# A change to a kernel

A Trainium2 kernel in raw Bass. Each change is traced through the code before it is run; then its result is given, and at the end why.

## The inputs

From the reference program:

~~~python
kernel_name = 'mk_vit_tower_cls_d1_tok_img1024_r4_31c033'
~~~

The reference program's inputs, by name, type and shape:

~~~text
x: float32 [64, 3, 96, 96]
cls_tok: float32 [1, 1, 256]
L0_tok_W: float32 [256, 768]
L0_tok_b: float32 [256]
L0_tok_pos_embd: float32 [1, 36, 256]
L0_attn_Wq: float32 [256, 256]
L0_attn_Wk: float32 [256, 256]
L0_attn_Wv: float32 [256, 256]
L0_attn_Wo: float32 [256, 256]
L0_ffn_gate_w: float32 [16, 256]
L0_ffn_gate_bias: float32 [16]
L0_ffn_w1: float32 [16, 128, 256]
L0_ffn_w2: float32 [16, 256, 128]
L0_ffn_w3: float32 [16, 128, 256]
L0_ffn_ws1: float32 [128, 256]
L0_ffn_ws2: float32 [256, 128]
L0_ffn_ws3: float32 [128, 256]
~~~

## The kernel

This version passes the check below. Parts that the changes do not touch are left out, as marked.

~~~python
from contextlib import ExitStack
import numpy as np
import concourse.bass as bass
from concourse import mybir
ALU = mybir.AluOpType
ACT = mybir.ActivationFunctionType
AX = mybir.AxisListType
F32 = mybir.dt.float32
F32R = mybir.dt.float32r
BF16 = mybir.dt.bfloat16
P = 128
B, N, D = 64, 37, 256
HEADS, HD = 16, 16
PC = 6
E, TOPK = 16, 4
GROUPS, TOPG = 4, 2
ITERS = 8
IMGS = B // ITERS
TOK = IMGS * N
TILES = -(-TOK // P)
ROWS = [min(P, TOK - P * t) for t in range(TILES)]
PAIRS = IMGS // 2
HG = 8
NE = E + 1
# ... lines 25 to 33 stand in the diff
        def sb(name, shape, dt=F32):
            return ctx.enter_context(nc.sbuf_tensor(name, shape, dt))
        wp_s = sb("wp_s", [P, PC, D])
        tab = sb("tab", [P, TILES, D])
        w_s = sb("w_s", [P, 4, 2, D])
        gate_s = sb("gate_s", [P, 2, E])
        gb_s = sb("gb_s", [P, TILES, E])
        wexp_h = sb("wexp_h", [P, NE, 6, P], F32R)
        wexp_l = sb("wexp_l", [P, NE, 6, P], F32R)
        id_s = sb("id_s", [P, P])
        idb_s = sb("idb_s", [P, N], BF16)
        causal_s = sb("causal_s", [P, HG, N], BF16)
        hmask_s = sb("hmask_s", [P, HG])
        vmask_s = sb("vmask_s", [2 * N, D])
        below_s = sb("below_s", [P, E, E])
        half_s = sb("half_s", [P, 1])
        eps_s = sb("eps_s", [P, 1])
        shared_s = sb("shared_s", [P, 1])
        x_s = sb("x_s", [P, PC, TOK])
        h_nat = sb("h_nat", [P, TILES, D])
        xn = sb("xn", [P, TILES, D])
# ... lines 55 to 61 stand in the diff
        rstd = sb("rstd", [P, 2, TILES])
        qT = sb("qT", [P, 2, IMGS, N])
        kT = sb("kT", [P, 2, IMGS, N])
        oT = qT[:].rearrange("p g m t -> p g (m t)")
# ... lines 66 to 68 left out
        ecmp = work[:, 0:2 * TILES * E * E].rearrange("p (s t e f) -> p s t e f", s=2, t=TILES, e=E)
        causal_f = work[:, 0:HG * N].rearrange("p (h k) -> p h k", h=HG)
# ... lines 71 to 73 left out
        bdv = sb("bdv", [2 * N, IMGS, D])
# ... lines 75 to 78 left out
        lg = sb("lg", [P, TILES, E])
        lg1 = sb("lg1", [P, TILES, E])
        sc = sb("sc", [P, TILES, E])
        biased = sb("biased", [P, TILES, E])
        gmax = sb("gmax", [P, TILES, GROUPS])
        gcmp = sb("gcmp", [P, 2, TILES, GROUPS, GROUPS])
        grank = sb("grank", [P, TILES, GROUPS])
        keep = sb("keep", [P, TILES, GROUPS])
        kneg = sb("kneg", [P, TILES, GROUPS])
        sm = sb("sm", [P, TILES, E])
        rank = sb("rank", [P, TILES, E])
        comb = sb("comb", [P, TILES, E])
        combT = sb("combT", [E, TOK])
# ... lines 92 to 95 left out
        g_h = sb("g_h", [P, 2, TOK], F32R)
        g_l = sb("g_l", [P, 2, TOK], F32R)
        yo = sb("yo", [P, 2, TOK])
        front = [ctx.enter_context(nc.psum_tensor(f"front{b}", [P, 512], F32)) for b in range(4)]
# ... lines 100 to 122 stand in the diff
            before = 0
            for name, n in FILL.items():
                if name == slot:
                    return range(before - 1, before - 1 + n)
                before += n
# ... lines 128 to 158 stand in the diff
            pool.memset(eps_s[:], EPS).then_inc(S["init"], 1)
            pool.memset(shared_s[:], 0.5).then_inc(S["init"], 1)
# ... lines 161 to 172 stand in the diff
                if j is not None:
                    for k in passes(slot):
                        if k + 1 < NE:
                            weigh(j, k + 1)
# ... lines 177 to 210 stand in the diff
                        split_weights(range(4 * p, min(4 * p + 4, NE)))
                    if p < PAIRS:
                        if p + 1 < PAIRS:
# ... lines 214 to 220 stand in the diff
                    experts(j, f"att{p}b")
                experts(j, "wo")
                rstds(i, 1, "h2_agg", "h2_var", "h2_rstd")
                for slot in ("norm2", "turn2", "route0", "route1", "route2"):
                    experts(j, slot)
            iteration(0, None)
            with pool.Fori(1, ITERS) as i:
                iteration(i, i - 1)
            for slot in FILL:
                experts(ITERS - 1, slot)
        @block.scalar
        def _(act):
            act.dma_start(x_s[:], xT[0]).then_inc(S["x_in"], 16)
            def experts(j, slot):
# ... lines 235 to 283 stand in the diff
                                ACT.Copy).then_inc(S["pt_ok"], 1)
                    experts(j, f"att{p}b")
# ... lines 286 to 310 stand in the diff
            with act.Fori(1, ITERS - 1) as i:
                iteration(i, i - 1, True)
            iteration(ITERS - 1, ITERS - 2, False)
            for slot in FILL:
                experts(ITERS - 1, slot)
            act.wait_ge(S["yo_ok"], ITERS)
            act.dma_start(out[:, :, (ITERS - 1) * TOK:ITERS * TOK], yo[:]).then_inc(S["stored"], 16)
            act.wait_ge(S["stored"], 16 * ITERS)
        @block.vector
        def _(dve):
# ... lines 321 to 393 stand in the diff
                        hmask_s[:, None, :, None].to_broadcast([P, 2, HG, N]),
                        ALU.mult).then_inc(S["bdk0"], 1)
                heads_apart(0)
# ... lines 397 to 411 stand in the diff
                                front[g][0:SPAN, 0:HG * N].rearrange("p (h k) -> p h k", h=HG),
                                nmax[0:SPAN, p % 2, HG * g:HG * g + HG, None].to_broadcast([SPAN, HG, N]), ALU.add)
                        a.then_inc(S["s_sub"], 1)
                        if p + 1 < PAIRS:
# ... lines 416 to 479 stand in the diff
                iteration(i, i - 1)
            for slot in FILL:
# ... lines 482 to 487 stand in the diff
                pe.matmul(o, stat_h, mov_h, start=first, stop=False)
                pe.matmul(o, stat_h, mov_l, start=False, stop=False)
# ... lines 490 to 504 stand in the diff
                m.then_inc(S["y_ps"], 1)
            def experts(j, slot):
                if j is None:
# ... lines 508 to 566 stand in the diff
                                pe.matmul(o, idb_s[:], causal_s[:].rearrange("k h q -> k (h q)"),
                                          start=True, stop=False)
                                m = pe.matmul(o, qT[:, g, 2 * p + im], bdk[:, g, im], start=False, stop=True)
                        m.then_inc(S["s_ps"], 1)
# ... lines 571 to 581 stand in the diff
                                m = pe.transpose(front[2 + hf][0:2 * N, P * c:P * c + SPAN],
                                                 ex[0:SPAN, q % 2, h:h + 2].rearrange("p h k -> p (h k)"),
                                                 id_s[0:SPAN, 0:SPAN])
# ... lines 585 to 592 stand in the diff
                                    m = pe.matmul(front[2][32 * c:32 * c + 32, col:col + N],
                                                  bdv[:, 2 * q + im, P * hf + 32 * c:P * hf + 32 * c + 32],
# ... lines 595 to 634 stand in the diff
    def rows(a):
        return np.ascontiguousarray(a.reshape(-1, P, a.shape[-1]).transpose(1, 0, 2))
    def tiled(a):
        full = np.zeros((TILES * P, a.shape[-1]), a.dtype)
# ... lines 639 to 641 left out
    G = x.shape[-1] // 16
    patches = x.reshape(B, 3, G, 16, G, 16).transpose(1, 3, 5, 0, 2, 4).reshape(PC * P, B, G * G)
    xT = np.zeros((PC * P, B, N), x.dtype)
    xT[:, :, 1:] = patches
    xT = xT.reshape(PC, P, ITERS, TOK).transpose(2, 1, 0, 3)
    pos = np.concatenate([inp["cls_tok"][0], inp["L0_tok_pos_embd"][0]])
    bias = np.zeros((N, D), x.dtype)
    bias[1:] = inp["L0_tok_b"]
    wqkvo = np.stack([rows(inp["L0_attn_" + n]) for n in ("Wq", "Wk", "Wv", "Wo")], axis=1)
# ... lines 651 to 653 left out
    up = np.stack([w1, w3], axis=1).reshape(NE, 2, P, 2, P).transpose(4, 0, 1, 3, 2).reshape(P, NE, 4, P)
    down = w2.transpose(2, 0, 1).reshape(P, NE, 2, P)
    ch = np.arange(D)
    causal = np.where(np.arange(N)[None, :] > np.arange(P)[:, None], NEG, 0.0)
    causal[N:] = 0.0
    return {
        "xT": xT, "wpT": rows(inp["L0_tok_W"].T), "pos": tiled(np.tile(pos, (IMGS, 1))),
        "bias": tiled(np.tile(bias, (IMGS, 1))), "wqkvo": wqkvo, "gateT": rows(inp["L0_ffn_gate_w"].T),
        "gbias": np.broadcast_to(inp["L0_ffn_gate_bias"], (P, TILES, E)), "wexp": np.concatenate([up, down], axis=2),
        "ident": np.eye(P, dtype=np.float32),
        "causal": np.repeat(causal[:, None], HG, axis=1).astype(np.float32),
        "hmask": (np.arange(P)[:, None] // HD == np.arange(HG)).astype(np.float32),
        "vmask": (np.arange(2 * N)[:, None] // N == ch // HD % 2).astype(np.float32),
        "below": np.broadcast_to(np.tri(E, k=-1, dtype=np.float32), (P, E, E)),
    }
def kernel(**inputs):
# ... lines 670 to 674 left out
    for name, a in laid.items():
        a = np.ascontiguousarray(a)
        arrays[f"in_{name}_dram"] = a
        args.append(nc.dram_tensor(f"in_{name}_dram", a.shape, mybir.dt.from_np(a.dtype), kind="ExternalInput").ap())
    args.append(nc.dram_tensor("out_dram", (P, 2, B * N), F32, kind="ExternalOutput").ap())
    args.append(nc.dram_tensor("token_weights", (ITERS, E, TOK), F32, kind="Internal").ap())
# ... lines 681 to 683 left out
    return np.ascontiguousarray(got.transpose(2, 1, 0)).reshape(B, N, D)
~~~

## The check

Each version is built for the chip and then run in the instruction-level simulator with its race detector on. The run must end, and the outputs must be finite and agree with the reference within bounds. A version can fail by a data race, a semaphore race, a deadlock, NaN or inf, wrong values, a read of memory that it has not written, or a refusal by the build. The simulator fills memory that was never written with NaN and refuses most reads of bytes that still belong to an earlier tile. The race detector takes semaphore waits and drains, with what follows from them, as order. Queue order serves between TensorE's matmuls and transposes, except in the row-tile case below; on another engine it does not order a compute instruction's write after an earlier compute instruction's read, whatever the distance. It also counts as data races, when nothing orders them, two engines on one PSUM bank and 32-partition quadrant, reads included; two matmuls from different row tiles of one tiling mode into one bank and quadrant; and two Pool instructions in which different Q7 cores both read or both write the same 16 partitions, the cores being counted from each operand's start partition. A wait on an engine's compute instruction covers its earlier compute instructions. Most reads of SBUF or PSUM bytes last written under another tensor's name are refused, padding included.

## Change 1, to the kernel above

~~~diff
--- before.py
+++ after.py
@@ -25,9 +25,9 @@
 EPS = 1e-5
 NEG = -1e30
 SPAN = 64 + N
-FILL = {"start": 1, "patch": 1, "norm1": 1, "turn1": 1, "v": 1, "att0a": 1, "att1a": 1, "att1b": 1, "att2a": 1,
-        "att2b": 1, "att3a": 1, "att3b": 1, "att4a": 1, "wo": 1, "norm2": 1, "turn2": 1, "route0": 1, "route1": 1,
-        "route2": 1}
+FILL = {"start": 1, "norm1": 1, "turn1": 1, "v": 1, "att0a": 1, "att1a": 1, "att1b": 1, "att2a": 1, "att2b": 1,
+        "att3a": 1, "att3b": 1, "att4a": 1, "att4b": 1, "wo": 1, "norm2": 1, "turn2": 1,
+        "route0": 1, "route1": 1, "route2": 1}
 assert sum(FILL.values()) == NE + 2
 def build(nc, xT, wpT, pos, bias, wqkvo, gateT, gbias, wexp, ident, causal, hmask, vmask, below, out, comb_dram):
     with ExitStack() as ctx:
@@ -55,7 +55,7 @@
         h2 = sb("h2", [P, TILES, D])
         hnT = h2[:].rearrange("p t d -> p (t d)")[:, 0:2 * TOK].rearrange("p (c t) -> p c t", c=2)
         tT = sb("tT", [P, 4, TOK])
-        hdup = tT[:].rearrange("p a t -> p (a t)").rearrange("p (c m r t) -> p c m r t", c=2, r=2, t=N)
+        v_sb = tT[:].rearrange("p a t -> p (a t)")[0:2 * N, 0:PAIRS * D].rearrange("p (m d) -> p m d", d=D)
         st = sb("st", [P, 2, TILES, 6])
         mv = sb("mv", [P, 2, TILES, 2])
         ve = sb("ve", [P, 2, TILES])
@@ -100,23 +100,20 @@
         ps_h1, ps_h3, ps_y0, ps_y1 = (ctx.enter_context(nc.psum_tensor(n, [P, 512], F32))
                                       for n in ("ps_h1", "ps_h3", "ps_y0", "ps_y1"))
         names = """x_in w_in raw_in0 raw_in1 raw_h raw_l tab_sum init
-        dup_ok patched h_ok h_stat h_agg h_var h_rstd xn_ok xT_ps hnT_ok qk_ps qk_ok v_ps bdv_ok
+        wp_in table_in v_ok v_in patched h_ok h_stat h_agg h_var h_rstd xn_ok xT_ps hnT_ok qk_ps qk_ok v_ps bdv_ok
         bdk0 bdk1 s_ps s_max s_sub s_exp s_sum s_inv s_norm pt_ps pt_ok o_ps o_ok
         wo_ps h2_ok h2_stat h2_agg h2_var h2_rstd x2_ok t2_ps t2_ok xh_ok xl_ok h2T_ok lg_ps lg_exp
         route_step comb_ok ct_ps ct_ok cb_stored cb_in0 cb_in1
         up_ps th_ok s1_ok u_ok g_ok gh_ok gl_ok y_ps yo_ok yo_free stored""".split()
         S = {n: ctx.enter_context(nc.semaphore(n)) for n in names}
         block = ctx.enter_context(nc.Block())
-        CONST_LOADS = 11
+        TABLE_LOADS = 3
+        CONST_LOADS = 7
         INITS = 10
         ROUTE_STEPS = 18
+        PATCH_BANKS = (2, 3, 0)
         def tile(t):
             return slice(P * t, P * t + ROWS[t])
-        def wait(eng, name, value):
-            if not (isinstance(value, int) and value <= 0):
-                eng.wait_ge(S[name], value)
-        def settled(eng):
-            eng.wait_ge(S["w_in"], 16 * CONST_LOADS)
         def parity(buf, i):
             return buf[:, bass.ds(i % 2, 1)].rearrange("p b c t -> p (b c) t")
         def passes(slot):
@@ -128,31 +125,34 @@
             return range(0)
         @block.sync
         def _(sp):
-            for dst, src in ((wp_s[:], wpT), (tab[:], pos), (h2[:], bias), (id_s[:], ident), (w_s[:], wqkvo),
-                             (causal_f, causal), (hmask_s[:], hmask), (vmask_s[:], vmask), (gate_s[:], gateT),
+            sp.dma_start(wp_s[:], wpT).then_inc(S["wp_in"], 16)
+            for dst, src in ((tab[:], pos), (h2[:], bias), (id_s[:], ident)):
+                sp.dma_start(dst, src).then_inc(S["table_in"], 16)
+            for dst, src in ((w_s[:], wqkvo), (causal_f, causal), (hmask_s[:], hmask), (vmask_s[:], vmask), (gate_s[:], gateT),
                              (gb_s[:], gbias), (below_s[:], below)):
                 sp.dma_start(dst, src).then_inc(S["w_in"], 16)
             for e in range(NE):
-                wait(sp, "raw_l", e - 1)
+                if e >= 2:
+                    sp.wait_ge(S["raw_l"], e - 1)
                 sp.dma_start(raw[:, e % 2], wexp[:, e]).then_inc(S[f"raw_in{e % 2}"], 16)
-            def weights_rows(i):
-                wait(sp, "ct_ok", i + 1)
+            def weights_rows(i, first):
+                sp.wait_ge(S["ct_ok"], i + 1)
                 sp.dma_start(comb_dram[bass.ds(i, 1)].rearrange("i e t -> (i e) t"), combT[:]) \
                     .then_inc(S["cb_stored"], 16)
-                wait(sp, "cb_stored", (i + 1) * 16)
+                sp.wait_ge(S["cb_stored"], (i + 1) * 16)
                 for q in range(E // 2):
                     if q >= 2:
-                        wait(sp, "g_ok", i * NE + 2 * q - 1)
-                    else:
-                        wait(sp, "g_ok", (i - 1) * NE + NE - 2 + 2 * q)
+                        sp.wait_ge(S["g_ok"], i * NE + 2 * q - 1)
+                    elif not first:
+                        sp.wait_ge(S["g_ok"], (i - 1) * NE + NE - 2 + 2 * q)
                     src = comb_dram[bass.ds(i, 1), 2 * q:2 * q + 2].rearrange("i e t -> i (e t)")
                     sp.dma_start(cb[:, q % 2].rearrange("p e t -> p (e t)"), src.to_broadcast([P, 2 * TOK])) \
                         .then_inc(S[f"cb_in{q % 2}"], 16)
-            weights_rows(0)
+            weights_rows(0, True)
             with sp.Fori(1, ITERS) as i:
-                weights_rows(i)
+                weights_rows(i, False)
             for slot in range(2):
-                wait(sp, f"cb_in{slot}", 16 * ITERS * E // 4)
+                sp.wait_ge(S[f"cb_in{slot}"], 16 * ITERS * E // 4)
         @block.gpsimd
         def _(pool):
             pool.memset(half_s[:], -0.5).then_inc(S["init"], 1)
@@ -161,12 +161,12 @@
             pool.wait_ge(S["init"], INITS)
             pool.wait_ge(S["w_in"], 16 * CONST_LOADS)
             def weigh(j, k):
-                wait(pool, "u_ok", j * NE + k + 1)
+                pool.wait_ge(S["u_ok"], j * NE + k + 1)
                 if k >= 1:
                     q = (k - 1) // 2
-                    wait(pool, f"cb_in{q % 2}", 16 * (j * (E // 4) + q // 2 + 1))
+                    pool.wait_ge(S[f"cb_in{q % 2}"], 16 * (j * (E // 4) + q // 2 + 1))
                 if k >= 1:
-                    wait(pool, "gl_ok", j * NE + k)
+                    pool.wait_ge(S["gl_ok"], j * NE + k)
                 weights = cb[:, (k - 1) // 2 % 2, (k - 1) % 2] if k else shared_s[:].to_broadcast([P, TOK])
                 pool.tensor_tensor(gs, us, weights, ALU.mult).then_inc(S["g_ok"], 1)
             def experts(j, slot):
@@ -177,34 +177,38 @@
             def rstds(i, which, agg, var, done):
                 for t in range(TILES):
                     r = ROWS[t]
-                    wait(pool, agg, i * TILES + t + 1)
+                    pool.wait_ge(S[agg], i * TILES + t + 1)
                     pool.tensor_tensor(ve[0:r, which, t:t + 1], mv[0:r, which, t, 1:2], eps_s[0:r],
                                        ALU.add).then_inc(S[var], 1)
-                    wait(pool, var, i * TILES + t + 1)
+                    pool.wait_ge(S[var], i * TILES + t + 1)
                     pool.tensor_tensor(rstd[0:r, which, t:t + 1], ve[0:r, which, t:t + 1], half_s[0:r],
                                        ALU.pow).then_inc(S[done], 1)
             def split_weights(es):
                 for e in es:
-                    wait(pool, "raw_h", e + 1)
+                    pool.wait_ge(S["raw_h"], e + 1)
                     pool.tensor_tensor(wexp_l[:, e], raw[:, e % 2], wexp_h[:, e].bitcast(F32),
                                        ALU.subtract).then_inc(S["raw_l"], 1)
             def iteration(i, j):
                 experts(j, "start")
-                experts(j, "patch")
                 rstds(i, 0, "h_agg", "h_var", "h_rstd")
                 for slot in ("norm1", "turn1"):
                     experts(j, slot)
                 def heads_apart(p):
                     if p == 0:
-                        wait(pool, "qk_ok", i * 4 + 4)
+                        pool.wait_ge(S["qk_ok"], i * 4 + 4)
                     else:
-                        wait(pool, "s_ps", i * PAIRS + p)
+                        pool.wait_ge(S["s_ps"], i * PAIRS + p)
                     pool.tensor_tensor(
                         bdk[:, 1].rearrange("p m (h k) -> p m h k", h=HG),
                         kT[:, 1, 2 * p:2 * p + 2, None, :].to_broadcast([P, 2, HG, N]),
                         hmask_s[:, None, :, None].to_broadcast([P, 2, HG, N]),
                         ALU.mult).then_inc(S["bdk1"], 1)
                 heads_apart(0)
+                pool.wait_ge(S["v_in"], (i + 1) * 64)
+                for m in range(0, IMGS, 2):
+                    pool.tensor_tensor(bdv[:, m:m + 2], bdv[:, m:m + 2],
+                                       vmask_s[:, None, :].to_broadcast([2 * N, 2, D]),
+                                       ALU.mult).then_inc(S["bdv_ok"], 1)
                 experts(j, "v")
                 for p in range(PAIRS + 1):
                     if j is None:
@@ -214,7 +218,7 @@
                             heads_apart(p + 1)
                     experts(j, f"att{p}a")
                     if p < PAIRS:
-                        wait(pool, "s_inv", i * PAIRS + p + 1)
+                        pool.wait_ge(S["s_inv"], i * PAIRS + p + 1)
                         pool.tensor_tensor(ex[0:SPAN, p % 2], ex[0:SPAN, p % 2],
                                            rinv[0:SPAN, p % 2, :, None].to_broadcast([SPAN, HEADS, N]),
                                            ALU.mult).then_inc(S["s_norm"], 1)
@@ -235,49 +239,57 @@
                 if j is not None:
                     for k in passes(slot):
                         if 0 <= k < NE:
-                            wait(act, "g_ok", j * NE + k + 1)
+                            act.wait_ge(S["g_ok"], j * NE + k + 1)
                             if k >= 2:
-                                wait(act, "y_ps", j * NE + k - 1)
+                                act.wait_ge(S["y_ps"], j * NE + k - 1)
                             act.activation(g_h[:, k % 2], gs, ACT.Copy).then_inc(S["gh_ok"], 1)
                         if k + 1 < NE:
-                            wait(act, "up_ps", j * NE + k + 2)
+                            act.wait_ge(S["up_ps"], j * NE + k + 2)
                             if k >= 0:
-                                wait(act, "s1_ok", j * NE + k + 1)
+                                act.wait_ge(S["s1_ok"], j * NE + k + 1)
                             act.activation(th, ps_h1[:, 0:TOK], ACT.Tanh, scale=0.5).then_inc(S["th_ok"], 1)
             def split_weights(es):
                 for e in es:
                     act.wait_ge(S[f"raw_in{e % 2}"], 16 * (e // 2 + 1))
                     act.activation(wexp_h[:, e], raw[:, e % 2], ACT.Copy).then_inc(S["raw_h"], 1)
             def iteration(i, j, more):
+                if more:
+                    act.wait_ge(S["patched"], (i + 1) * TILES)
+                    act.dma_start(x_s[:], xT[bass.ds(i + 1, 1)].rearrange("i p c t -> p (i c) t")) \
+                        .then_inc(S["x_in"], 16)
                 experts(j, "start")
-                experts(j, "patch")
                 experts(j, "norm1")
                 for t in range(TILES):
-                    wait(act, "xT_ps", i * TILES + t + 1)
+                    act.wait_ge(S["xT_ps"], i * TILES + t + 1)
                     act.activation(hnT[:, :, tile(t)],
                                    front[2 + t % 2][:, 0:2 * P].rearrange("p (c t) -> p c t", c=2)[:, :, 0:ROWS[t]],
                                    ACT.Copy).then_inc(S["hnT_ok"], 1)
-                if more:
-                    act.dma_start(x_s[:], xT[bass.ds(i + 1, 1)].rearrange("i p c t -> p (i c) t")) \
-                        .then_inc(S["x_in"], 16)
                 experts(j, "turn1")
                 for n in range(4):
                     g, is_k = divmod(n, 2)
-                    wait(act, "qk_ps", i * 4 + n + 1)
+                    act.wait_ge(S["qk_ps"], i * 4 + n + 1)
                     act.activation((kT if is_k else qT)[:, g], front[n][:, 0:TOK].rearrange("p (m t) -> p m t", t=N),
                                    ACT.Copy, scale=1.0 if is_k else HD ** -0.5).then_inc(S["qk_ok"], 1)
+                for p in range(PAIRS):
+                    act.wait_ge(S["v_ps"], i * PAIRS + p + 1)
+                    act.activation(v_sb[:, p], front[p][0:2 * N, 0:D], ACT.Copy).then_inc(S["v_ok"], 1)
+                act.wait_ge(S["v_ok"], (i + 1) * PAIRS)
+                for r in range(2):
+                    for im in range(2):
+                        act.dma_start(bdv[N * r:N * r + N].rearrange("t (p m) d -> t p m d", m=2)[:, :, im],
+                                      v_sb[N * im:N * im + N]).then_inc(S["v_in"], 16)
                 experts(j, "v")
                 for p in range(PAIRS + 1):
                     if j is None:
                         split_weights(range(4 * p, min(4 * p + 4, NE)))
                     if p < PAIRS:
-                        wait(act, "s_sub", i * PAIRS + p + 1)
+                        act.wait_ge(S["s_sub"], i * PAIRS + p + 1)
                         act.activation(ex[0:SPAN, p % 2], ex[0:SPAN, p % 2], ACT.Exp).then_inc(S["s_exp"], 1)
                     experts(j, f"att{p}a")
                     if p >= 1:
                         q = p - 1
                         for hf in range(2):
-                            wait(act, "pt_ps", (i * PAIRS + q) * 2 + hf + 1)
+                            act.wait_ge(S["pt_ps"], (i * PAIRS + q) * 2 + hf + 1)
                             act.activation(
                                 ptT[:, 4 * hf:4 * hf + 4],
                                 front[2 + hf][0:2 * N, :].rearrange("p (c m t) -> p c m t", c=4, m=2)[:, :, :, 0:N],
@@ -286,25 +298,25 @@
                 experts(j, "wo")
                 experts(j, "norm2")
                 for t in range(TILES):
-                    wait(act, "t2_ps", i * TILES + t + 1)
+                    act.wait_ge(S["t2_ps"], i * TILES + t + 1)
                     act.activation(tT[:, :, tile(t)],
                                    front[2 + t % 2][:].rearrange("p (c t) -> p c t", c=4)[:, :, 0:ROWS[t]],
                                    ACT.Copy).then_inc(S["t2_ok"], 1)
-                settled(act)
-                wait(act, "t2_ok", (i + 1) * TILES)
+                act.wait_ge(S["w_in"], 16 * CONST_LOADS)
+                act.wait_ge(S["t2_ok"], (i + 1) * TILES)
                 act.activation(parity(x_h, i), tT[:, 2:4], ACT.Copy).then_inc(S["xh_ok"], 1)
                 experts(j, "turn2")
-                wait(act, "lg_ps", i + 1)
+                act.wait_ge(S["lg_ps"], i + 1)
                 act.activation(lg[:], front[0][:, 0:TILES * E].rearrange("p (t e) -> p t e", e=E), ACT.Exp,
                                scale=-1.0).then_inc(S["lg_exp"], 1)
                 for slot in ("route0", "route1", "route2"):
                     experts(j, slot)
                 if j is not None:
-                    wait(act, "yo_ok", j + 1)
+                    act.wait_ge(S["yo_ok"], j + 1)
                     act.dma_start(out[:, :, bass.ds(j * TOK, TOK)], yo[:]).then_inc(S["stored"], 16)
-                    wait(act, "stored", (j + 1) * 16)
+                    act.wait_ge(S["stored"], (j + 1) * 16)
                     act.sem_inc(S["yo_free"], 1)
-                wait(act, "ct_ps", i + 1)
+                act.wait_ge(S["ct_ps"], i + 1)
                 act.activation(combT[:], front[1][0:E, 0:TOK], ACT.Copy).then_inc(S["ct_ok"], 1)
             act.sem_inc(S["yo_free"], 1)
             iteration(0, None, True)
@@ -321,73 +333,64 @@
             for b in front:
                 dve.memset(b[:], 0.0).then_inc(S["init"], 1)
             dve.memset(xn[:], 0.0).then_inc(S["init"], 1)
+            dve.wait_ge(S["table_in"], 16 * TABLE_LOADS)
+            dve.tensor_tensor(tab[:], tab[:], h2[:], ALU.add).then_inc(S["tab_sum"], 1)
             dve.wait_ge(S["w_in"], 16 * CONST_LOADS)
             dve.tensor_copy(idb_s[:], id_s[:, 0:N]).then_inc(S["init"], 1)
             dve.tensor_copy(causal_s[:], causal_f).then_inc(S["init"], 1)
-            dve.tensor_tensor(tab[:], tab[:], h2[:], ALU.add).then_inc(S["tab_sum"], 1)
             dve.wait_ge(S["tab_sum"], 1)
             def experts(j, slot):
                 if j is None:
                     return
                 for k in passes(slot):
                     if 0 <= k < NE:
-                        wait(dve, "gh_ok", j * NE + k + 1)
+                        dve.wait_ge(S["gh_ok"], j * NE + k + 1)
                         if k >= 2:
-                            wait(dve, "y_ps", j * NE + k - 1)
+                            dve.wait_ge(S["y_ps"], j * NE + k - 1)
                         dve.tensor_tensor(g_l[:, k % 2], gs, g_h[:, k % 2].bitcast(F32),
                                           ALU.subtract).then_inc(S["gl_ok"], 1)
                     if k + 1 < NE:
-                        wait(dve, "th_ok", j * NE + k + 2)
+                        dve.wait_ge(S["th_ok"], j * NE + k + 2)
                         dve.scalar_tensor_tensor(s1, th, 1.0, ps_h1[:, 0:TOK], ALU.add,
                                                  ALU.mult).then_inc(S["s1_ok"], 1)
-                        wait(dve, "s1_ok", j * NE + k + 2)
+                        dve.wait_ge(S["s1_ok"], j * NE + k + 2)
                         if k >= 0:
-                            wait(dve, "g_ok", j * NE + k + 1)
+                            dve.wait_ge(S["g_ok"], j * NE + k + 1)
                         dve.tensor_tensor(us, s1, ps_h3[:, 0:TOK],
                                           ALU.mult).then_inc(S["u_ok"], 1)
                 if slot == "route2":
-                    wait(dve, "y_ps", (j + 1) * NE)
-                    wait(dve, "yo_free", j + 1)
+                    dve.wait_ge(S["y_ps"], (j + 1) * NE)
+                    dve.wait_ge(S["yo_free"], j + 1)
                     res = parity(h2T, j)
                     dve.tensor_tensor(yo[:, 0], ps_y0[:, 0:TOK], res[:, 0], ALU.add)
                     dve.tensor_tensor(yo[:, 1], ps_y1[:, 0:TOK], res[:, 1], ALU.add).then_inc(S["yo_ok"], 1)
             def iteration(i, j):
-                def layernorm(which, ps, other, res, pre, done, gap):
+                def layernorm(which, banks, ps, other, res, pre, done):
                     for t in range(TILES):
                         r = ROWS[t]
-                        if t == 2 and gap:
-                            experts(j, gap)
-                        wait(dve, ps, i * TILES + t + 1)
-                        dve.tensor_tensor(res[0:r, t], front[t % 2][0:r, 0:D], other[0:r, t],
+                        dve.wait_ge(S[ps], i * TILES + t + 1)
+                        dve.tensor_tensor(res[0:r, t], front[banks[t]][0:r, 0:D], other[0:r, t],
                                           ALU.add).then_inc(S[pre + "_ok"], 1)
-                        wait(dve, pre + "_ok", i * TILES + t + 1)
+                        dve.wait_ge(S[pre + "_ok"], i * TILES + t + 1)
                         dve.bn_stats(st[0:r, which, t], res[0:r, t]).then_inc(S[pre + "_stat"], 1)
-                        settled(dve)
-                        wait(dve, pre + "_stat", i * TILES + t + 1)
+                        dve.wait_ge(S["w_in"], 16 * CONST_LOADS)
+                        dve.wait_ge(S[pre + "_stat"], i * TILES + t + 1)
                         dve.bn_aggr(mv[0:r, which, t], st[0:r, which, t]).then_inc(S[pre + "_agg"], 1)
                     for t in range(TILES):
                         r = ROWS[t]
-                        wait(dve, pre + "_agg", i * TILES + t + 1)
-                        wait(dve, pre + "_rstd", i * TILES + t + 1)
+                        dve.wait_ge(S[pre + "_agg"], i * TILES + t + 1)
+                        dve.wait_ge(S[pre + "_rstd"], i * TILES + t + 1)
                         dve.tensor_scalar(xn[0:r, t], res[0:r, t], mv[0:r, which, t, 0:1],
                                           rstd[0:r, which, t:t + 1], ALU.subtract, ALU.mult).then_inc(S[done], 1)
                 experts(j, "start")
-                layernorm(0, "patched", tab, h_nat, "h", "xn_ok", "patch")
+                layernorm(0, PATCH_BANKS, "patched", tab, h_nat, "h", "xn_ok")
                 experts(j, "norm1")
                 experts(j, "turn1")
-                wait(dve, "hnT_ok", (i + 1) * TILES)
-                for c in range(2):
-                    dve.tensor_copy(hdup[:, c], hnT[:, c].rearrange("p (m t) -> p m t", t=N)[:, :, None, :]
-                                    .to_broadcast([P, IMGS, 2, N])).then_inc(S["dup_ok"], 1)
-                for m in range(IMGS):
-                    wait(dve, "v_ps", i * IMGS + m + 1)
-                    dve.tensor_tensor(bdv[:, m], front[m % 4][0:2 * N, 0:D], vmask_s[:],
-                                      ALU.mult).then_inc(S["bdv_ok"], 1)
                 def heads_apart(p):
                     if p == 0:
-                        wait(dve, "qk_ok", i * 4 + 4)
+                        dve.wait_ge(S["qk_ok"], i * 4 + 4)
                     if p >= 1:
-                        wait(dve, "s_ps", i * PAIRS + p)
+                        dve.wait_ge(S["s_ps"], i * PAIRS + p)
                     dve.tensor_tensor(
                         bdk[:, 0].rearrange("p m (h k) -> p m h k", h=HG),
                         kT[:, 0, 2 * p:2 * p + 2, None, :].to_broadcast([P, 2, HG, N]),
@@ -397,15 +400,15 @@
                 experts(j, "v")
                 for p in range(PAIRS + 1):
                     if p < PAIRS:
-                        wait(dve, "s_ps", i * PAIRS + p + 1)
+                        dve.wait_ge(S["s_ps"], i * PAIRS + p + 1)
                         for g in range(2):
                             a = dve.tensor_reduce(nmax[0:SPAN, p % 2, HG * g:HG * g + HG],
                                                   front[g][0:SPAN, 0:HG * N].rearrange("p (h k) -> p h k", h=HG),
                                                   AX.X, ALU.max, negate=True)
                         a.then_inc(S["s_max"], 1)
-                        wait(dve, "s_max", i * PAIRS + p + 1)
+                        dve.wait_ge(S["s_max"], i * PAIRS + p + 1)
                         if p >= 2:
-                            wait(dve, "pt_ps", (i * PAIRS + p - 1) * 2)
+                            dve.wait_ge(S["pt_ps"], (i * PAIRS + p - 1) * 2)
                         for g in range(2):
                             a = dve.tensor_tensor(
                                 ex[0:SPAN, p % 2, HG * g:HG * g + HG],
@@ -416,64 +419,80 @@
                             heads_apart(p + 1)
                     experts(j, f"att{p}a")
                     if p < PAIRS:
-                        wait(dve, "s_exp", i * PAIRS + p + 1)
+                        dve.wait_ge(S["s_exp"], i * PAIRS + p + 1)
                         dve.tensor_reduce(rsum[0:SPAN, p % 2], ex[0:SPAN, p % 2], AX.X,
                                           ALU.add).then_inc(S["s_sum"], 1)
-                        wait(dve, "s_sum", i * PAIRS + p + 1)
+                        dve.wait_ge(S["s_sum"], i * PAIRS + p + 1)
                         dve.reciprocal(rinv[0:SPAN, p % 2], rsum[0:SPAN, p % 2]).then_inc(S["s_inv"], 1)
                     experts(j, f"att{p}b")
                     if p >= 1:
                         q = p - 1
-                        wait(dve, "o_ps", i * PAIRS + q + 1)
+                        dve.wait_ge(S["o_ps"], i * PAIRS + q + 1)
                         dve.tensor_copy(oT[:, :, 2 * N * q:2 * N * (q + 1)],
                                         front[2][:, 0:4 * N].rearrange("p (g t) -> p g t", g=2)) \
                             .then_inc(S["o_ok"], 1)
                 experts(j, "wo")
-                layernorm(1, "wo_ps", h_nat, h2, "h2", "x2_ok", None)
+                layernorm(1, (0, 1, 0), "wo_ps", h_nat, h2, "h2", "x2_ok")
                 experts(j, "norm2")
-                settled(dve)
-                wait(dve, "t2_ok", (i + 1) * TILES)
+                dve.wait_ge(S["w_in"], 16 * CONST_LOADS)
+                dve.wait_ge(S["t2_ok"], (i + 1) * TILES)
                 dve.tensor_copy(parity(h2T, i), tT[:, 0:2]).then_inc(S["h2T_ok"], 1)
-                wait(dve, "xh_ok", i + 1)
+                dve.wait_ge(S["xh_ok"], i + 1)
                 dve.tensor_tensor(parity(x_l, i), tT[:, 2:4], parity(x_h, i).bitcast(F32),
                                   ALU.subtract).then_inc(S["xl_ok"], 1)
                 experts(j, "turn2")
-                steps = 0
-                def step(ins):
-                    nonlocal steps
-                    steps += 1
-                    ins.then_inc(S["route_step"], 1)
-                    wait(dve, "route_step", i * ROUTE_STEPS + steps)
-                wait(dve, "lg_exp", i + 1)
-                step(dve.tensor_scalar(lg1[:], lg[:], 1.0, None, ALU.add))
-                step(dve.reciprocal(sc[:], lg1[:]))
-                step(dve.tensor_tensor(biased[:], sc[:], gb_s[:], ALU.add))
+                r = i * ROUTE_STEPS
+                dve.wait_ge(S["lg_exp"], i + 1)
+                dve.tensor_scalar(lg1[:], lg[:], 1.0, None, ALU.add).then_inc(S["route_step"], 1)
+                dve.wait_ge(S["route_step"], r + 1)
+                dve.reciprocal(sc[:], lg1[:]).then_inc(S["route_step"], 1)
+                dve.wait_ge(S["route_step"], r + 2)
+                dve.tensor_tensor(biased[:], sc[:], gb_s[:], ALU.add).then_inc(S["route_step"], 1)
+                dve.wait_ge(S["route_step"], r + 3)
                 by_group = biased[:].rearrange("p t (g k) -> p (t g) k", g=GROUPS)
-                step(dve.tensor_reduce(gmax[:].rearrange("p t g -> p (t g)"), by_group, AX.X, ALU.max))
-                def ranks(val, n, gt, eq, res):
-                    mine = val[:, :, :, None].to_broadcast([P, TILES, n, n])
-                    other = val[:, :, None, :].to_broadcast([P, TILES, n, n])
-                    lower = below_s[:, None, 0:n, 0:n].to_broadcast([P, TILES, n, n])
-                    dve.tensor_tensor(gt, other, mine, ALU.is_gt)
-                    step(dve.tensor_tensor(eq, other, mine, ALU.is_equal))
-                    step(dve.tensor_tensor(eq, eq, lower, ALU.mult))
-                    step(dve.tensor_tensor(gt, gt, eq, ALU.add))
-                    step(dve.tensor_reduce(res, gt, AX.X, ALU.add))
-                ranks(gmax, GROUPS, gcmp[:, 0], gcmp[:, 1], grank[:])
+                dve.tensor_reduce(gmax[:].rearrange("p t g -> p (t g)"), by_group, AX.X, ALU.max).then_inc(S["route_step"], 1)
+                dve.wait_ge(S["route_step"], r + 4)
+                mine = gmax[:, :, :, None].to_broadcast([P, TILES, GROUPS, GROUPS])
+                other = gmax[:, :, None, :].to_broadcast([P, TILES, GROUPS, GROUPS])
+                lower = below_s[:, None, 0:GROUPS, 0:GROUPS].to_broadcast([P, TILES, GROUPS, GROUPS])
+                dve.tensor_tensor(gcmp[:, 0], other, mine, ALU.is_gt)
+                dve.tensor_tensor(gcmp[:, 1], other, mine, ALU.is_equal).then_inc(S["route_step"], 1)
+                dve.wait_ge(S["route_step"], r + 5)
+                dve.tensor_tensor(gcmp[:, 1], gcmp[:, 1], lower, ALU.mult).then_inc(S["route_step"], 1)
+                dve.wait_ge(S["route_step"], r + 6)
+                dve.tensor_tensor(gcmp[:, 0], gcmp[:, 0], gcmp[:, 1], ALU.add).then_inc(S["route_step"], 1)
+                dve.wait_ge(S["route_step"], r + 7)
+                dve.tensor_reduce(grank[:], gcmp[:, 0], AX.X, ALU.add).then_inc(S["route_step"], 1)
+                dve.wait_ge(S["route_step"], r + 8)
                 experts(j, "route0")
-                step(dve.tensor_scalar(keep[:], grank[:], float(TOPG), None, ALU.is_lt))
-                step(dve.tensor_scalar(kneg[:], keep[:], -1.0, -NEG, ALU.add, ALU.mult))
+                dve.tensor_scalar(keep[:], grank[:], float(TOPG), None, ALU.is_lt).then_inc(S["route_step"], 1)
+                dve.wait_ge(S["route_step"], r + 9)
+                dve.tensor_scalar(kneg[:], keep[:], -1.0, -NEG, ALU.add, ALU.mult).then_inc(S["route_step"], 1)
+                dve.wait_ge(S["route_step"], r + 10)
                 masked = sm[:].rearrange("p t (g k) -> p (t g) k", g=GROUPS)
                 shape = [P, TILES * GROUPS, E // GROUPS]
-                step(dve.tensor_tensor(masked, by_group,
-                                       keep[:].rearrange("p t g -> p (t g)")[:, :, None].to_broadcast(shape), ALU.mult))
-                step(dve.tensor_tensor(masked, masked,
-                                       kneg[:].rearrange("p t g -> p (t g)")[:, :, None].to_broadcast(shape), ALU.add))
+                dve.tensor_tensor(masked, by_group,
+                                  keep[:].rearrange("p t g -> p (t g)")[:, :, None].to_broadcast(shape), ALU.mult).then_inc(S["route_step"], 1)
+                dve.wait_ge(S["route_step"], r + 11)
+                dve.tensor_tensor(masked, masked,
+                                  kneg[:].rearrange("p t g -> p (t g)")[:, :, None].to_broadcast(shape), ALU.add).then_inc(S["route_step"], 1)
+                dve.wait_ge(S["route_step"], r + 12)
                 experts(j, "route1")
-                ranks(sm, E, ecmp[:, 0], ecmp[:, 1], rank[:])
-                step(dve.tensor_scalar(rank[:], rank[:], float(TOPK), 0.5, ALU.is_lt, ALU.mult))
-                step(dve.tensor_tensor(comb[:], rank[:], sc[:], ALU.mult))
-                assert steps == ROUTE_STEPS
+                mine = sm[:, :, :, None].to_broadcast([P, TILES, E, E])
+                other = sm[:, :, None, :].to_broadcast([P, TILES, E, E])
+                lower = below_s[:, None, 0:E, 0:E].to_broadcast([P, TILES, E, E])
+                dve.tensor_tensor(ecmp[:, 0], other, mine, ALU.is_gt)
+                dve.tensor_tensor(ecmp[:, 1], other, mine, ALU.is_equal).then_inc(S["route_step"], 1)
+                dve.wait_ge(S["route_step"], r + 13)
+                dve.tensor_tensor(ecmp[:, 1], ecmp[:, 1], lower, ALU.mult).then_inc(S["route_step"], 1)
+                dve.wait_ge(S["route_step"], r + 14)
+                dve.tensor_tensor(ecmp[:, 0], ecmp[:, 0], ecmp[:, 1], ALU.add).then_inc(S["route_step"], 1)
+                dve.wait_ge(S["route_step"], r + 15)
+                dve.tensor_reduce(rank[:], ecmp[:, 0], AX.X, ALU.add).then_inc(S["route_step"], 1)
+                dve.wait_ge(S["route_step"], r + 16)
+                dve.tensor_scalar(rank[:], rank[:], float(TOPK), 0.5, ALU.is_lt, ALU.mult).then_inc(S["route_step"], 1)
+                dve.wait_ge(S["route_step"], r + 17)
+                dve.tensor_tensor(comb[:], rank[:], sc[:], ALU.mult).then_inc(S["route_step"], 1)
                 experts(j, "route2")
             iteration(0, None)
             with dve.Fori(1, ITERS) as i:
@@ -482,6 +501,16 @@
                 experts(ITERS - 1, slot)
         @block.tensor
         def _(pe):
+            def patch(t):
+                for c in range(PC):
+                    m = pe.matmul(front[PATCH_BANKS[t]][0:ROWS[t], 0:D], x_s[:, c, tile(t)], wp_s[:, c],
+                                  start=(c == 0), stop=(c == PC - 1))
+                m.then_inc(S["patched"], 1)
+            pe.wait_ge(S["init"], 5)
+            pe.wait_ge(S["x_in"], 16)
+            pe.wait_ge(S["wp_in"], 16)
+            for t in range(TILES):
+                patch(t)
             pe.wait_ge(S["w_in"], 16 * CONST_LOADS)
             pe.wait_ge(S["init"], INITS)
             def split_product(o, stat_h, stat_l, mov_h, mov_l, first, last):
@@ -490,15 +519,17 @@
                 return pe.matmul(o, stat_l, mov_h, start=False, stop=last)
             def up(j, k):
                 for w, o in ((0, ps_h1), (1, ps_h3)):
-                    if k >= 1:
-                        wait(pe, "u_ok" if w else "s1_ok", j * NE + k)
+                    if k >= 1 and w == 0:
+                        pe.wait_ge(S["s1_ok"], j * NE + k)
+                    if k >= 1 and w == 1:
+                        pe.wait_ge(S["u_ok"], j * NE + k)
                     for d in range(2):
                         c = 2 * w + d
                         m = split_product(o[:, 0:TOK], wexp_h[:, k, c], wexp_l[:, k, c],
                                           parity(x_h, j)[:, d], parity(x_l, j)[:, d], d == 0, d == 1)
                 m.then_inc(S["up_ps"], 1)
             def down(j, k):
-                wait(pe, "gl_ok", j * NE + k + 1)
+                pe.wait_ge(S["gl_ok"], j * NE + k + 1)
                 for d, o in ((0, ps_y0), (1, ps_y1)):
                     m = split_product(o[:, 0:TOK], wexp_h[:, k, 4 + d], wexp_l[:, k, 4 + d],
                                       g_h[:, k % 2], g_l[:, k % 2], k == 0, k == NE - 1)
@@ -508,59 +539,46 @@
                     return
                 for k in passes(slot):
                     if k == -1:
-                        wait(pe, "xl_ok", j + 1)
+                        pe.wait_ge(S["xl_ok"], j + 1)
                     if k + 1 < NE:
                         up(j, k + 1)
                     if 1 <= k <= NE:
                         down(j, k - 1)
-            def iteration(i, j):
+            def iteration(i, j, more):
                 experts(j, "start")
-                wait(pe, "x_in", i * 16 + 16)
-                for t in range(TILES):
-                    if t == 1:
-                        wait(pe, "ct_ok", i)
-                    if t == 2:
-                        experts(j, "patch")
-                        wait(pe, "h_ok", i * TILES + t - 1)
-                    for c in range(PC):
-                        m = pe.matmul(front[t % 2][0:ROWS[t], 0:D], x_s[:, c, tile(t)], wp_s[:, c],
-                                      start=(c == 0), stop=(c == PC - 1))
-                    m.then_inc(S["patched"], 1)
                 experts(j, "norm1")
                 for t in range(TILES):
-                    wait(pe, "xn_ok", i * TILES + t + 1)
+                    pe.wait_ge(S["xn_ok"], i * TILES + t + 1)
                     if t >= 2:
-                        wait(pe, "hnT_ok", i * TILES + t - 1)
+                        pe.wait_ge(S["hnT_ok"], i * TILES + t - 1)
                     for c in range(2):
                         m = pe.transpose(front[2 + t % 2][:, P * c:P * c + P], xn[:, t, P * c:P * c + P], id_s[:])
                     m.then_inc(S["xT_ps"], 1)
                 experts(j, "turn1")
-                wait(pe, "hnT_ok", (i + 1) * TILES)
+                pe.wait_ge(S["hnT_ok"], (i + 1) * TILES)
                 for n in range(4):
                     g, is_k = divmod(n, 2)
+                    if n == 1 and j is not None:
+                        pe.wait_ge(S["ct_ok"], i)
                     for c in range(2):
                         m = pe.matmul(front[n][:, 0:TOK], w_s[:, is_k, c, P * g:P * g + P], hnT[:, c],
                                       start=(c == 0), stop=(c == 1))
                     m.then_inc(S["qk_ps"], 1)
-                wait(pe, "dup_ok", (i + 1) * 2)
-                for im in range(IMGS):
-                    if im < 4:
-                        wait(pe, "qk_ok", i * 4 + im + 1)
-                    else:
-                        wait(pe, "bdv_ok", i * IMGS + im - 3)
+                for p in range(PAIRS):
+                    pe.wait_ge(S["qk_ok"], i * 4 + p + 1)
                     for c in range(2):
-                        m = pe.matmul(front[im % 4][0:2 * N, 0:D], hdup[:, c, im].rearrange("p r t -> p (r t)"),
-                                      w_s[:, 2, c], start=(c == 0), stop=(c == 1))
+                        m = pe.matmul(front[p][0:2 * N, 0:D], hnT[:, c, 2 * N * p:2 * N * (p + 1)], w_s[:, 2, c],
+                                      start=(c == 0), stop=(c == 1))
                     m.then_inc(S["v_ps"], 1)
                 experts(j, "v")
                 for p in range(PAIRS + 1):
                     if p < PAIRS:
-                        wait(pe, "bdk0", i * PAIRS + p + 1)
-                        wait(pe, "bdk1", i * PAIRS + p + 1)
+                        pe.wait_ge(S["bdk0"], i * PAIRS + p + 1)
+                        pe.wait_ge(S["bdk1"], i * PAIRS + p + 1)
                         if p == 0:
-                            wait(pe, "bdv_ok", i * IMGS + 6)
+                            pe.wait_ge(S["v_ok"], (i + 1) * PAIRS)
                         else:
-                            wait(pe, "s_sub", i * PAIRS + p)
+                            pe.wait_ge(S["s_sub"], i * PAIRS + p)
                         for g in range(2):
                             for im in range(2):
                                 o = front[g][64 * im:64 * im + N, 0:HG * N]
@@ -571,11 +589,9 @@
                     experts(j, f"att{p}a")
                     if p >= 1:
                         q = p - 1
-                        wait(pe, "s_norm", i * PAIRS + q + 1)
-                        if q == 0:
-                            wait(pe, "bdv_ok", i * IMGS + IMGS)
-                        else:
-                            wait(pe, "o_ok", i * PAIRS + q)
+                        pe.wait_ge(S["s_norm"], i * PAIRS + q + 1)
+                        if q >= 1:
+                            pe.wait_ge(S["o_ok"], i * PAIRS + q)
                         for hf in range(2):
                             for c in range(4):
                                 h = 8 * hf + 2 * c
@@ -585,8 +601,9 @@
                             m.then_inc(S["pt_ps"], 1)
                     experts(j, f"att{p}b")
                     if p >= 1:
+                        pe.wait_ge(S["bdv_ok"], i * PAIRS + q + 1)
                         for hf in range(2):
-                            wait(pe, "pt_ok", (i * PAIRS + q) * 2 + hf + 1)
+                            pe.wait_ge(S["pt_ok"], (i * PAIRS + q) * 2 + hf + 1)
                             for im in range(2):
                                 for c in range(4):
                                     col = 2 * N * hf + N * im
@@ -595,40 +612,50 @@
                                                   ptT[:, 4 * hf + c, im], start=True, stop=True)
                         m.then_inc(S["o_ps"], 1)
                 experts(j, "wo")
-                wait(pe, "o_ok", (i + 1) * PAIRS)
+                pe.wait_ge(S["o_ok"], (i + 1) * PAIRS)
                 for t in range(TILES):
                     if t >= 2:
-                        wait(pe, "h2_ok", i * TILES + t - 1)
+                        pe.wait_ge(S["h2_ok"], i * TILES + t - 1)
                     for c in range(2):
                         m = pe.matmul(front[t % 2][0:ROWS[t], 0:D], oT[:, c, tile(t)], w_s[:, 3, c],
                                       start=(c == 0), stop=(c == 1))
                     m.then_inc(S["wo_ps"], 1)
                 experts(j, "norm2")
                 for t in range(TILES):
-                    wait(pe, "x2_ok", i * TILES + t + 1)
+                    pe.wait_ge(S["x2_ok"], i * TILES + t + 1)
                     if t >= 2:
-                        wait(pe, "t2_ok", i * TILES + t - 1)
+                        pe.wait_ge(S["t2_ok"], i * TILES + t - 1)
                     for c in range(4):
                         src = h2 if c < 2 else xn
                         m = pe.transpose(front[2 + t % 2][:, P * c:P * c + P], src[:, t, P * (c % 2):P * (c % 2) + P],
                                          id_s[:])
                     m.then_inc(S["t2_ps"], 1)
                 experts(j, "turn2")
-                wait(pe, "t2_ok", (i + 1) * TILES)
+                pe.wait_ge(S["t2_ok"], (i + 1) * TILES)
                 for t in range(TILES):
                     for c in range(2):
                         m = pe.matmul(front[0][0:ROWS[t], E * t:E * t + E], tT[:, 2 + c, tile(t)], gate_s[:, c],
                                       start=(c == 0), stop=(c == 1))
                 m.then_inc(S["lg_ps"], 1)
-                for slot in ("route0", "route1", "route2"):
-                    experts(j, slot)
-                wait(pe, "route_step", (i + 1) * ROUTE_STEPS)
+                if more:
+                    pe.wait_ge(S["x_in"], (i + 2) * 16)
+                    patch(0)
+                experts(j, "route0")
+                if more:
+                    patch(1)
+                experts(j, "route1")
+                if more:
+                    pe.wait_ge(S["lg_exp"], i + 1)
+                    patch(2)
+                experts(j, "route2")
+                pe.wait_ge(S["route_step"], (i + 1) * ROUTE_STEPS)
                 for t in range(TILES):
                     m = pe.transpose(front[1][0:E, tile(t)], comb[0:ROWS[t], t], id_s[0:ROWS[t], 0:ROWS[t]])
                 m.then_inc(S["ct_ps"], 1)
-            iteration(0, None)
-            with pe.Fori(1, ITERS) as i:
-                iteration(i, i - 1)
+            iteration(0, None, True)
+            with pe.Fori(1, ITERS - 1) as i:
+                iteration(i, i - 1, True)
+            iteration(ITERS - 1, ITERS - 2, False)
             for slot in FILL:
                 experts(ITERS - 1, slot)
 def _lay_out(inp):
~~~

### Trace

1. Diff in order.
   - `FILL` drops "patch" and adds "att4b".
   - `hdup` goes. `v_sb` appears as a view of `tT`.
   - Semaphores `wp_in`, `table_in`, `v_ok`, `v_in` replace `dup_ok`. `CONST_LOADS` is 7, `TABLE_LOADS` 3, and `PATCH_BANKS` is (2, 3, 0).
   - `wait` and `settled` are inlined.
   - Sync splits its constant loads, and `weights_rows` gains `first`.
   - Pool masks `bdv` in place.
   - Scalar issues the `x_s` load at iteration start, evacuates V into `v_sb`, and issues four DMAs into `bdv`.
   - Vector moves the `tab` sum ahead of the `w_in` wait, takes bank lists in `layernorm`, loses the V masking, and has its route steps unrolled.
   - Tensor gains `patch(t)`, a prologue with `init` at 5, pairwise V matmuls, patches inside the route phase, and a `more` flag.

2. Sizes. TOK = 296, TILES = 3, ROWS = 128, 128, 40, PAIRS = 4, NE = 17. `FILL` counts 4 + 9 + 3 + 3 = 19 = NE + 2, so the assertion holds. "att0b" is absent and `passes` yields `range(0)`. `v_sb` needs 4·256 = 1024 of tT's 1184 columns on 74 partitions, so it fits.

3. Load counts. Sync issues wp on `wp_in`, three loads on `table_in`, and seven on `w_in` (w_s, causal_f, hmask, vmask, gate, gb, below). Both full-count waits match. The tab sum reads tab and h2, both under `table_in` 48. `idb_s` needs id_s, also covered by that wait. For sync, `raw_l` is skipped for e < 2, as the old helper did. For q = 0, 1 in the first trip the old values were −2 and 0, both skipped; `first` reproduces that.

4. The prologue on Tensor: `pe.wait_ge(S["init"], 5)`, then x_in, wp_in, then `patch(0)` into front[2], `patch(1)` into front[3], `patch(2)` into front[0]. Who increments `init`? Pool does so for half_s, eps_s and shared_s: 3. Vector does so for `for b in front: dve.memset(b[:], 0.0)`: 4, for xn: 1, then for idb_s and causal_s: 2. The total is 10 = `INITS`. Vector's first five increments are evidently what the 5 has in mind.

5. Can 5 be met otherwise? Pool and Vector run unordered. Three Pool memsets plus front[0] and front[1] give 5 while front[2] and front[3] are not yet cleared. Five Vector memsets with no Pool increment also give 5. So different increments can satisfy the same wait. The full-count waits at `INITS` elsewhere do not have this trait, because every increment is needed for 10.

6. Does a later wait restore the order? `x_in` comes from a Scalar DMA and `wp_in` from a sync DMA, and neither waits on Vector. The wait on `INITS` comes after the three patches. So `patch(0)` writes front[2] with nothing ordering it after Vector's memset of front[2]: the same bank and quadrants on two engines. The Trainium skill's PSUM page makes such an overlap of Tensor and Vector a collision. The DMA time may hide it in practice, but time is not an order. The ambiguous wait itself comes before the matmul.

7. V path on Tensor. Pair p waits `qk_ok` at i·4 + p + 1, which is Scalar's read of front[p], and writes front[p][0:74, 0:256]. Stationary `hnT[:, c, 74p:74p+74]` is contiguous. Scalar waits `v_ps` at i·4 + p + 1 and copies to `v_sb[:, p]`. Old readers of tT are Tensor's gate matmuls, which precede v_ps in queue order, and Vector's `h2T` copy and `xl` subtract, which lie ahead of the `xn_ok` that Tensor waited for. Scalar's own x_h copy of the previous trip is covered because Tensor's later `up` waits `xl_ok`, which follows `xh_ok`. Closed.

8. V DMAs. The source is [37, 4, 256] from rows 37·im, and the destination is `bdv[37r:37r+37]` at images 2p + im, with the same shape. Values: pair p's row 37·im + t is image 2p + im, token t. That matches. Each iteration adds 4·16 = 64, and Pool waits (i + 1)·64, so trip 0 is 64, trip 3 is 256 and trip 7 is 512. The next group cannot start until Tensor passes `bdv_ok`. Prior readers of bdv, the o matmuls, precede the new `v_ps`.

9. The mask: Pool multiplies bdv[:, m:m+2] by vmask_s broadcast, SBUF only and all starting at partition 0, so cores keep their own partitions. Four increments per trip match `bdv_ok` at i·4 + q + 1. Does t2's write to tT race the DMA's read of v_sb? v_in → Pool → bdv_ok → Tensor o_ps → t2_ps → Scalar orders it.

10. Steady-state patches. Scalar waits `patched` (i + 1)·3 before reloading x_s. For i = 0 it is 3, supplied by the prologue. Tensor waits x_in (i + 2)·16 = 32 before `patch(0)`. front[2] and front[3] were drained by `t2_ok` (i + 1)·3. front[0] waits `lg_exp` i + 1. At i = 6 patched becomes 24; the last trip waits for no new patch, as `more` is False. front[1] holds comb until `ct_ok` i, waited before qk n = 1. front[0] at qk n = 0 follows `xn_ok`, after Vector's three adds.

11. Attention banks. s_ps p = 0 waits `v_ok` (i + 1)·4, covering Scalar's reads of all four banks, so dropping the `bdv_ok` wait ahead of pt is covered too. No cycle: Pool's v_in wait needs only Scalar work placed before "v", whose predecessors "turn1" Pool has already served.

12. Route steps: eight before route0, four before route1, six after. The last increment 18 is waited by Tensor. Vector no longer waits for it, and its next comb write comes an iteration later, behind Tensor waits. Unrolled operands equal the old ones.

13. Weighing. Everything after the prologue closes. The prologue wait at 5 on a semaphore that Pool and Vector both increment is ambiguous on every schedule, and it is met before the unordered bank writes that follow from it. The forecast is a semaphore race at that wait, with a data race on front[2] as the near alternative.

Verdict before the run: it fails with a semaphore race (chance of passing: 6 in 100).

### Result

The version failed with a semaphore race.

~~~text
SemaphoreRace: PE (I-1947) waits for semaphore $107 init >= 5, which can be met by Pool (I-200) (incremented it to 1), Pool (I-201) (incremented it to 2), DVE (I-1201) (incremented it to 3), Pool (I-202) (incremented it to 4), DVE (I-1202) (incremented it to 5) and also by DVE (I-1201) (incremented it to 3), DVE (I-1202) (incremented it to 5), DVE (I-1203) (incremented it to 6), DVE (I-1204) (incremented it to 7), DVE (I-1205) (incremented it to 8): on hardware the wait may pass after either.
~~~

## Trying a fix

Step 5 found it: PE's `init >= 5` is met by Pool's 3 plus DVE's first 2, or by DVE's own 5. PE needs the four `front` memsets; a full `INITS` wait would delay the early patches, so these memsets need their own semaphore.

~~~diff
--- before.py
+++ after.py
@@ -100,5 +100,5 @@
         ps_h1, ps_h3, ps_y0, ps_y1 = (ctx.enter_context(nc.psum_tensor(n, [P, 512], F32))
                                       for n in ("ps_h1", "ps_h3", "ps_y0", "ps_y1"))
-        names = """x_in w_in raw_in0 raw_in1 raw_h raw_l tab_sum init
+        names = """x_in w_in raw_in0 raw_in1 raw_h raw_l tab_sum init banks
         wp_in table_in v_ok v_in patched h_ok h_stat h_agg h_var h_rstd xn_ok xT_ps hnT_ok qk_ps qk_ok v_ps bdv_ok
         bdk0 bdk1 s_ps s_max s_sub s_exp s_sum s_inv s_norm pt_ps pt_ok o_ps o_ok
@@ -110,5 +110,5 @@
         TABLE_LOADS = 3
         CONST_LOADS = 7
-        INITS = 10
+        INITS = 6
         ROUTE_STEPS = 18
         PATCH_BANKS = (2, 3, 0)
@@ -332,5 +332,5 @@
         def _(dve):
             for b in front:
-                dve.memset(b[:], 0.0).then_inc(S["init"], 1)
+                dve.memset(b[:], 0.0).then_inc(S["banks"], 1)
             dve.memset(xn[:], 0.0).then_inc(S["init"], 1)
             dve.wait_ge(S["table_in"], 16 * TABLE_LOADS)
@@ -507,5 +507,5 @@
                                   start=(c == 0), stop=(c == PC - 1))
                 m.then_inc(S["patched"], 1)
-            pe.wait_ge(S["init"], 5)
+            pe.wait_ge(S["banks"], 4)
             pe.wait_ge(S["x_in"], 16)
             pe.wait_ge(S["wp_in"], 16)
~~~

Only Vector raises `banks`, once per front bank, so 4 has one meaning and orders all three prologue patches after the memsets. `init` keeps Pool's three plus `xn`, `idb_s` and `causal_s`: six, and both waits at `INITS` take the full count. The new risks are a miscount and one more semaphore. A fault in the V path or the route-phase patches could have been hidden, but their chains recount as closed. Chance of passing: 87 in 100.

The patched version passed the check.

The run confirms the repair in the check; the patched version was not run on a chip. It cures the fault: the wait for 4 on `banks` puts all four bank memsets before the prologue patches. No part of the change is given up, and the early patches stay ahead of the wait for `w_in`. Moving Pool's three increments to a semaphore of their own instead is another place to mend, not run.

## Why change 1 failed

The rule comes from the message: a wait that different sets of increments can meet is a semaphore race. Before the change Tensor waited for `INITS`, the full count, ahead of its first matmul, so every increment was needed.

A chip could be harmed: neither `x_in` nor `wp_in` waits on Vector, so `patch(0)` may write `front[2]` during its memset. The Trainium skill's "PSUM — Partial Sum Buffer" calls that a `PSUM_COLLISION`. A memset landing later could also erase patch sums. Not run; slow loads might hide it.

The trace in hindsight. Step 5 decided it, building on step 4's count of the increments. Step 6 named a second fault, the unordered Tensor write after Vector's memset of `front[2]`. The message does not report it, and the patched version lacks it, since `banks` at 4 covers all four memsets. The passing run shows no fault in the places closed in steps 7 to 12, whose lines the repair leaves alone.

To carry over. When a change adds a wait below the full count on a semaphore that two unordered engines increment, list every mix of increments that reaches the value. More than one mix fails the check, whatever the mixes cover. An increment ordered after the wait, or after the increments that the wait counted, makes no second mix. The mix that remains must include the writes which the wait is meant to cover.
